# A change to a kernel

A Trainium2 kernel in Tile for eight cores. Each change is traced through the code before it is run; then its result is given, and at the end why.

## The inputs

From the reference program:

~~~python
kernel_name = 'mk_early_fusion_d1_tok_img1024_r4_a8685e'
~~~

The reference program's inputs, by name, type and shape, before any split over the cores:

~~~text
x: bfloat16 [8, 256, 64, 2]
txt: bfloat16 [8, 512, 256]
L0_tok_log_dt: bfloat16 [256]
L0_tok_inv_A_real: bfloat16 [256, 64]
L0_tok_A_imag: bfloat16 [256, 64]
L0_tok_B_ri: bfloat16 [256, 64, 2]
L0_attn_Wq: bfloat16 [256, 1024]
L0_attn_Wk: bfloat16 [256, 256]
L0_attn_Wv: bfloat16 [256, 256]
L0_attn_Wo: bfloat16 [1024, 256]
L0_ffn_Wr: bfloat16 [256, 8]
L0_ffn_br: bfloat16 [8]
L0_ffn_W1: bfloat16 [8, 256, 512]
L0_ffn_b1: bfloat16 [8, 512]
L0_ffn_W2: bfloat16 [8, 512, 256]
L0_ffn_b2: bfloat16 [8, 256]
~~~

## The kernel

This version passes the check below.

~~~python
import numpy as np
import concourse.bass as bass
import concourse.tile as tile
from concourse import mybir
F32 = mybir.dt.float32
F16 = mybir.dt.float16
BF16 = mybir.dt.bfloat16
ACT = mybir.ActivationFunctionType
ALU = mybir.AluOpType
GROUPS = [list(range(8))]
EPS = 1e-5
NTXT = 512
NTOK = 256
L = 768
def input_shard_spec():
    c = ("core_a", "core_b", "hbm")
    return {
        "x": (None, c, None, None),
        "txt": (c, None, None),
        "L0_tok_log_dt": (c,),
        "L0_tok_inv_A_real": (c, None),
        "L0_tok_A_imag": (c, None),
        "L0_tok_B_ri": (c, None, None),
    }
def rope_table():
    inv = 1.0 / 10000.0 ** (np.arange(0, 64, 2, dtype=np.float64) / 64)
    f = np.arange(L, dtype=np.float64)[None, :] * inv[:, None]
    cos, sin = np.cos(f), np.sin(f)
    c64 = np.concatenate([cos, cos], 0)
    s64 = np.concatenate([-sin, sin], 0)
    return np.stack([np.tile(c64, (2, 1)), np.tile(s64, (2, 1))], 1).astype(np.float16)
def kernel(tc, ins, outs):
    nc = tc.nc
    out = outs[0]
    PS = bass.MemoryType.PSUM
    pe, dve, act, pool = nc.tensor, nc.vector, nc.scalar, nc.gpsimd
    cs_d = nc.inline_tensor(rope_table(), name="rope_cs")
    idb_d = nc.inline_tensor(np.eye(128, dtype=np.float32), name="ident_f32")
    with (
        tc.tile_pool(name="w", bufs=1) as wp,
        tc.tile_pool(name="wk", bufs=2) as wk,
        tc.tile_pool(name="pp", bufs=1) as pp,
        tc.tile_pool(name="sh", bufs=1) as sh_pool,
        tc.tile_pool(name="ps_s", bufs=2, space=PS) as ps_s,
        tc.tile_pool(name="ps_o", bufs=2, space=PS) as ps_o,
        tc.tile_pool(name="ps_m", bufs=2, space=PS) as ps_m,
    ):
        act.preload_act_table_set("natural_log_exp_and_others")
        txt_sb = wp.tile([128, 4, 256], BF16, name="txt_sb")
        nc.sync.dma_start(txt_sb[:], ins["txt"][0].rearrange("(t p) d -> p t d", p=128))
        idf = wp.tile([128, 128], F32, name="idf")
        nc.scalar.dma_start(idf[:], idb_d[:])
        wqk = wp.tile([128, 2, 1280], BF16, name="wqk")
        nc.sync.dma_start(wqk[:, :, 1024:1280], ins["L0_attn_Wk"][:, :].rearrange("(k p) n -> p k n", p=128))
        wq_src = ins["L0_attn_Wq"][:, :].rearrange("(k p) (a s g d) -> p k a s g d", p=128, a=2, s=2, g=4)
        wq_dst = wqk[:, :, 0:1024].rearrange("p k (a g s d) -> p k a g s d", a=2, g=4, s=2)
        def load_wq(a):
            for s in range(2):
                for k in range(2):
                    nc.sync.dma_start(wq_dst[:, k, a, :, s, :], wq_src[:, k, a, s])
        load_wq(0)
        a32 = wp.tile([32, 2, 64], BF16, name="a32")
        b32 = wp.tile([32, 64, 2], BF16, name="b32")
        ldt = wp.tile([32, 1], BF16, name="ldt")
        nc.scalar.dma_start(ldt[:], ins["L0_tok_log_dt"][:].unsqueeze(1))
        nc.scalar.dma_start(a32[:, 0, :], ins["L0_tok_inv_A_real"][:, :])
        nc.sync.dma_start(a32[:, 1, :], ins["L0_tok_A_imag"][:, :])
        cs = wp.tile([128, 2, L], F16, name="cs")
        nc.sync.dma_start(cs[:], cs_d[:, :, :])
        nc.sync.dma_start(b32[:], ins["L0_tok_B_ri"][:, :, :])
        xs = wp.tile([128, 2, 64, 2], BF16, name="xs")
        nc.sync.dma_start(
            xs[:], ins["x"][:, :, :, :].rearrange("c h n r -> (c h) (n r)").rearrange("(t p) f -> p t f", p=128)
            .rearrange("p t (n r) -> p t n r", r=2)
        )
        wv = wp.tile([128, 2, 256], BF16, name="wv")
        nc.sync.dma_start(wv[:], ins["L0_attn_Wv"][:, :].rearrange("(k p) n -> p k n", p=128))
        load_wq(1)
        wo = wp.tile([128, 8, 256], BF16, name="wo")
        wr = wp.tile([128, 2, 8], BF16, name="wr")
        br = wp.tile([128, 8], BF16, name="br")
        b1r = wp.tile([32, 128], BF16, name="b1r")
        b2s = wp.tile([8, 256], BF16, name="b2s")
        w1 = wp.tile([128, 8, 2, 512], BF16, name="w1")
        w2 = wp.tile([128, 8, 4, 256], BF16, name="w2")
        def late_loads():
            nc.sync.dma_start(wo[:], ins["L0_attn_Wo"][:, :].rearrange("(k p) n -> p k n", p=128))
            nc.sync.dma_start(wr[:], ins["L0_ffn_Wr"][:, :].rearrange("(k p) n -> p k n", p=128))
            nc.sync.dma_start(br[:], ins["L0_ffn_br"][:].partition_broadcast(128))
            nc.sync.dma_start(b1r[:], ins["L0_ffn_b1"][:, :].rearrange("e (f p) -> (e f) p", p=128))
            nc.sync.dma_start(b2s[:], ins["L0_ffn_b2"][:, :])
        def load_experts(e, n):
            nc.sync.dma_start(w1[:, e:e + n], ins["L0_ffn_W1"][e:e + n].rearrange("e (k p) n -> p e k n", p=128))
            nc.sync.dma_start(w2[:, e:e + n], ins["L0_ffn_W2"][e:e + n].rearrange("e (k p) n -> p e k n", p=128))
        late_loads()
        for e in range(0, 8, 2):
            load_experts(e, 2)
        idh = wp.tile([128, 128], F16, name="idh")
        dve.tensor_copy(idh[:], idf[:])
        idb = wp.tile([128, 128], BF16, name="idb")
        dve.tensor_copy(idb[:], idf[:])
        wsw = wp.tile([128, 2, 1280], BF16, name="wsw")
        def swap_columns(c0, n):
            for kt in range(2):
                src = wqk[:, kt, c0:c0 + n].rearrange("p (h s d) -> p h s d", s=2, d=32)
                dst = wsw[:, kt, c0:c0 + n].rearrange("p (h s d) -> p h s d", s=2, d=32)
                for s in range(2):
                    dve.tensor_copy(dst[:, :, s, :], src[:, :, 1 - s, :])
        xnT = wp.tile([128, 2, L], F16, name="xnT")
        qT = wp.tile([128, 8, L], F16, name="qT")
        kT = wp.tile([128, 2, L], F16, name="kT")
        vt = wp.tile([128, 6, 4, 65], F16, name="vt")
        dve.memset(vt[:, :, :, 64:65], 1.0)
        xtok = wp.tile([128, 2, 256], F32, name="xtok")
        def copy(eng, dst, src):
            if eng is act:
                act.activation(dst, src, ACT.Copy)
            else:
                eng.tensor_copy(dst, src)
        def resid(t):
            return xtok[:, t, :] if t < 2 else txt_sb[:, t - 2, :]
        def layer_norm(srcs, dst, tag):
            n = len(srcs)
            mv = wk.tile([128, n, 2], F32, name="mv" + tag, tag="mv" + tag)
            for i, s in enumerate(srcs):
                st = wk.tile([128, 6], F32, name="st" + tag, tag="st")
                dve.bn_stats(st[:], s)
                dve.bn_aggr(mv[:, i, :], st[:])
            r = wk.tile([128, n], F32, name="rs" + tag, tag="rs" + tag)
            ve = wk.tile([128, n], F32, name="ve" + tag, tag="ve" + tag)
            dve.tensor_scalar(ve[:], mv[:, :, 1], EPS, None, op0=ALU.add)
            act.activation(r[:], ve[:], ACT.Ln)
            act.activation(r[:], r[:], ACT.Exp, scale=-0.5)
            nb = wk.tile([128, n], F32, name="nb" + tag, tag="nb" + tag)
            dve.scalar_tensor_tensor(nb[:], mv[:, :, 0], -1.0, r[:], op0=ALU.mult, op1=ALU.mult)
            for i, s in enumerate(srcs):
                if i % 2 == 0:
                    act.activation(dst[:, i, :], s, ACT.Identity, scale=r[:, i:i + 1], bias=nb[:, i:i + 1])
                else:
                    dve.tensor_scalar(dst[:, i, :], s, r[:, i:i + 1], nb[:, i:i + 1], op0=ALU.mult, op1=ALU.add)
        def transpose_x(xn, n, dstT, c0, eng):
            pt = ps_m.tile([128, 2, n, 128], F16, name="pt", tag="m")
            for i in range(n):
                for k in range(2):
                    pe.transpose(pt[:, k, i, :], xn[:, i, k * 128:(k + 1) * 128], idh[:])
            copy(eng, dstT[:, :, c0:c0 + 128 * n], pt[:].rearrange("p k a b -> p k (a b)"))
        def project(cols, dst, add_eng):
            n = cols[0][2]
            m = len(cols)
            c0 = cols[0][1]
            sh = [128, m, n]
            t = wk.tile([128, 2, m, n], F16, name="t_rope", tag="t_rope", bufs=3)
            for v, w in enumerate((wqk, wsw)):
                ps = ps_m.tile([128, m, n], F32, name="ps_q", tag="m")
                for i, (j, _, _) in enumerate(cols):
                    for k in range(2):
                        pe.matmul(ps[:, i, :], w[:, k, j * 128:(j + 1) * 128], xnT[:, k, c0:c0 + n],
                                  start=k == 0, stop=k == 1)
                dve.tensor_tensor(t[:, v], ps[:], cs[:, v:v + 1, c0:c0 + n].to_broadcast(sh), op=ALU.mult)
            return add_eng.tensor_tensor(dst, t[:, 0], t[:, 1], op=ALU.add)
        def project_v(t, eng):
            ps = ps_m.tile([128, 256], F32, name="ps_v", tag="m")
            for k in range(2):
                pe.matmul(ps[:], xnT[:, k, t * 128:(t + 1) * 128], wv[:, k, :], start=k == 0, stop=k == 1)
            copy(eng, vt[:, t, :, 0:64], ps[:].rearrange("p (v d) -> p v d", v=4))
        def scores(j, kt, c0):
            p = pp.tile([128, 2, 2, 256], BF16, name="p", tag="p", bufs=10)
            ps = ps_s.tile([128, 2, 2, 256], F32, name="ps_s", tag="s")
            kp = j // 4
            for i in range(2):
                for s in range(2):
                    pe.matmul(ps[:, s, i, :], kT[64 * s:64 * s + 64, kp, (kt + i) * 128:(kt + i + 1) * 128],
                              qT[64 * s:64 * s + 64, j, c0:c0 + 256], start=True, stop=True)
            act.activation(p[:], ps[:], ACT.Exp, scale=0.125)
            return p
        rinv = wp.tile([128, 6, 16], F32, name="rinv")
        on = wp.tile([128, 6, 16, 64], F16, name="on")
        part = wp.tile([128, 2, 8, 2, 2, 65], F32, name="part")
        def weigh(j, pt):
            kp = j // 4
            po = ps_o.tile([128, 2, 2, 65], F32, name="po", tag="o")
            n = len(pt) * 8
            i = 0
            for kt in pt:
                for d in range(2):
                    for s in range(2):
                        for q in range(2):
                            pe.matmul(po[:, s, q, :], pt[kt][:, s, d, q * 128:(q + 1) * 128], vt[:, kt + d, 2 * kp + s, :],
                                      start=i == 0, stop=i >= n - 4, skip_group_check=True)
                            i += 1
            return po
        def normalise(j, po, t0, eng):
            kp, g = divmod(j, 4)
            hv = rinv[:, t0:t0 + 2, 8 * kp:8 * kp + 8].rearrange("p t (s g) -> p s t g", g=4)[:, :, :, g]
            dve.reciprocal(hv, po[:, :, :, 64])
            ov = on[:, t0:t0 + 2, 8 * kp:8 * kp + 8, :].rearrange("p t (s g) d -> p s t g d", g=4)[:, :, :, g, :]
            eng.tensor_tensor(ov, po[:, :, :, 0:64], hv.unsqueeze(3).to_broadcast([128, 2, 2, 64]), op=ALU.mult)
        h2 = wp.tile([128, 6, 256], F32, name="h2")
        def out_proj(t):
            pt = ps_m.tile([128, 8, 128], F16, name="pt_o", tag="m")
            flat = on[:, t].rearrange("p h d -> p (h d)")
            for i in range(8):
                pe.transpose(pt[:, i, :], flat[:, i * 128:(i + 1) * 128], idh[:])
            oT = wk.tile([128, 8, 128], F16, name="oT", tag="oT")
            copy(act, oT[:], pt[:])
            ph = ps_m.tile([128, 256], F32, name="ps_h", tag="m")
            for i in range(8):
                pe.matmul(ph[:], oT[:, i, :], wo[:, i, :], start=i == 0, stop=i == 7)
            dve.tensor_tensor(h2[:, t, :], ph[:], resid(t), op=ALU.add)
        for h in range(2):
            xn_txt = wk.tile([128, 2, 256], F16, name="xn_txt", tag="xn")
            layer_norm([txt_sb[:, 2 * h + i, :] for i in range(2)], xn_txt, "a")
            transpose_x(xn_txt, 2, xnT, NTOK + 256 * h, dve)
        def project_k_txt(kp, eng):
            project([(8 + kp, NTOK, NTXT)], kT[:, kp:kp + 1, NTOK:L], eng)
        def project_q(j, c0, eng):
            return project([(j, c0, 256), (j + 1, c0, 256)], qT[:, j:j + 2, c0:c0 + 256], eng)
        swap_columns(1024, 256)
        project_k_txt(0, dve)
        swap_columns(0, 512)
        project_q(0, 256, dve)
        for t in range(2, 6):
            project_v(t, act)
        snd = wp.tile([128, 8, 2, 32], F32, name="snd")
        rcv = wp.tile([128, 8, 2, 32], F32, name="rcv")
        z = wk.tile([128, 2, 16], F32, name="z", bufs=1)
        s2 = wk.tile([128, 4, 16], F32, name="s2", bufs=1)
        Bs = wk.tile([128, 2, 1, 16], F32, name="Bs", bufs=1)
        C = wk.tile([128, 2, 8, 16], F16, name="C", bufs=1)
        E = wk.tile([128, 2, 4, 16], F32, name="E", bufs=1)
        BE = wk.tile([128, 2, 4, 16], F16, name="BE", bufs=1)
        W = sh_pool.tile([128, 2, 33, 16], F32, name="W", offset=0)
        T = sh_pool.tile([128, 2, 16, 16], F32, name="cT", offset=4224)
        U = sh_pool.tile([128, 2, 16, 16], F32, name="cU", offset=6272)
        Tp = sh_pool.tile([128, 2, 8, 16], F32, name="cTp", offset=20608)
        Up = sh_pool.tile([128, 2, 8, 16], F32, name="cUp", offset=21632)
        W16 = sh_pool.tile([128, 2, 16, 64], F16, name="W16", offset=8320)
        V16 = sh_pool.tile([128, 2, 33, 16], F16, name="V16", offset=22656)
        T16 = sh_pool.tile([128, 2, 32, 16], F16, name="T16", offset=12416)
        U16 = sh_pool.tile([128, 2, 32, 16], F16, name="U16", offset=14464)
        G16 = sh_pool.tile([128, 2, 4, 8, 16], F16, name="G16", offset=16512)
        def cmul(eng, dr, di, a, b, shape):
            m = shape[2]
            ar = a.to_broadcast(shape)
            t, u = (T16, U16) if a.dtype == F16 else (T, U) if eng is dve else (Tp, Up)
            t, u = t[:, :, 0:m, :], u[:, :, 0:m, :]
            eng.tensor_tensor(t, ar, b[:, 0:1].to_broadcast(shape), op=ALU.mult)
            eng.tensor_tensor(u, ar, b[:, 1:2].to_broadcast(shape), op=ALU.mult)
            eng.tensor_tensor(dr, t[:, 0], u[:, 1], op=ALU.subtract)
            eng.tensor_tensor(di, t[:, 1], u[:, 0], op=ALU.add)
        def tok_inputs():
            pr = ps_o.tile([128, 5, 16], F32, name="pr", tag="o")
            for hh in range(2):
                idc = idb[0:32, hh * 16:hh * 16 + 16]
                o = slice(hh * 64, hh * 64 + 64)
                pe.matmul(pr[o, 0, :], ldt[:].to_broadcast([32, 64]), idc, start=True, stop=True)
                pe.matmul(pr[o, 1, :], a32[:, 0, :], idc, start=True, stop=True)
                pe.matmul(pr[o, 2, :], a32[:, 1, :], idc, start=True, stop=True)
                pe.matmul(pr[o, 3, :], b32[:, :, 0], idc, start=True, stop=True)
                pe.matmul(pr[o, 4, :], b32[:, :, 1], idc, start=True, stop=True)
            pc = ps_o.tile([128, 2, 2, 64], F32, name="pc", tag="o")
            idv = idb[:].rearrange("p (c h j) -> p c h j", c=4, h=2)
            for hh in range(2):
                for r in range(2):
                    for t in range(2):
                        pe.matmul(pc[hh * 64:hh * 64 + 64, r, t, :], xs[:, t, :, r], idv[:, :, hh, :], start=True, stop=True)
            prs = wk.tile([128, 5, 16], F32, name="prs", bufs=1)
            act.activation(prs[:, 0:2], pr[:, 0:2, :], ACT.Exp)
            act.activation(prs[:, 2:5], pr[:, 2:5, :], ACT.Copy)
            act.activation(C[:], pc[:].rearrange("p r t (c j) -> p r (t c) j", j=16), ACT.Copy)
            dve.tensor_copy(Bs[:, :, 0, :], prs[:, 3:5, :])
            dve.scalar_tensor_tensor(z[:, 0, :], prs[:, 1, :], -0.5, prs[:, 0, :], op0=ALU.mult, op1=ALU.mult)
            dve.scalar_tensor_tensor(z[:, 1, :], prs[:, 2, :], 0.5, prs[:, 0, :], op0=ALU.mult, op1=ALU.mult)
        def tok_mobius():
            zz = wk.tile([128, 2, 16], F32, name="zz", bufs=1)
            dve.tensor_tensor(zz[:], z[:], z[:], op=ALU.mult)
            dve.tensor_tensor(s2[:, 0, :], zz[:, 0, :], zz[:, 1, :], op=ALU.add)
            dve.tensor_scalar(s2[:, 3, :], s2[:, 0, :], -1.0, 1.0, op0=ALU.mult, op1=ALU.add)
            dve.scalar_tensor_tensor(s2[:, 1, :], z[:, 0, :], -2.0, s2[:, 0, :], op0=ALU.mult, op1=ALU.add)
            dve.tensor_scalar(s2[:, 1, :], s2[:, 1, :], 1.0, None, op0=ALU.add)
            dve.reciprocal(s2[:, 2, :], s2[:, 1, :])
            pool.memset(W[:, 0, 0, :], 1.0)
            pool.memset(W[:, 1, 0, :], 0.0)
            dve.tensor_tensor(W[:, 0, 1, :], s2[:, 3, :], s2[:, 2, :], op=ALU.mult)
            dve.scalar_tensor_tensor(W[:, 1, 1, :], z[:, 1, :], 2.0, s2[:, 2, :], op0=ALU.mult, op1=ALU.mult)
        def tok_powers(m):
            cmul(pool if m < 16 else dve, W[:, 0, m + 1:2 * m + 1, :], W[:, 1, m + 1:2 * m + 1, :],
                 W[:, :, 1:m + 1, :], W[:, :, m:m + 1, :], [128, 2, m, 16])
        def tok_late_powers():
            pool.tensor_copy(E[:, :, 0, :], W[:, :, 0, :])
            cmul(pool, E[:, 0, 1:2, :], E[:, 1, 1:2, :], W[:, :, 32:33, :], W[:, :, 32:33, :], [128, 2, 1, 16])
            cmul(pool, E[:, 0, 2:3, :], E[:, 1, 2:3, :], E[:, :, 1:2, :], E[:, :, 1:2, :], [128, 2, 1, 16])
            cmul(pool, E[:, 0, 3:4, :], E[:, 1, 3:4, :], E[:, :, 1:2, :], E[:, :, 2:3, :], [128, 2, 1, 16])
            cmul(pool, BE[:, 0], BE[:, 1], E[:], Bs[:], [128, 2, 4, 16])
            act.activation(V16[:], W[:], ACT.Copy)
            for r in range(2):
                act.activation(W16[:, r, :, 0:33].rearrange("p j a -> p a j"), W[:, r], ACT.Copy)
        def tok_table():
            d = [W16[:, r, :, 33:64].rearrange("p j a -> p a j") for r in range(2)]
            cmul(dve, d[0], d[1], V16[:, :, 1:32, :], V16[:, :, 32:33, :], [128, 2, 31, 16])
        def tok_coeffs():
            sh = [128, 4, 8, 16]
            c = [C[:, r:r + 1].to_broadcast(sh) for r in range(2)]
            be = [BE[:, r].unsqueeze(2).to_broadcast(sh) for r in range(2)]
            t, u = (x[:].rearrange("p r (c k) j -> p (r c) k j", k=8)[:, 0:4] for x in (T16, U16))
            t2 = T16[:].rearrange("p r (c k) j -> p (r c) k j", k=8)[:, 4:8]
            u2 = U16[:].rearrange("p r (c k) j -> p (r c) k j", k=8)[:, 4:8]
            dve.tensor_tensor(t, c[0], be[0], op=ALU.mult)
            dve.tensor_tensor(u, c[1], be[1], op=ALU.mult)
            dve.tensor_tensor(G16[:, 0], t, u, op=ALU.subtract)
            dve.tensor_tensor(t2, c[0], be[1], op=ALU.mult)
            dve.tensor_tensor(u2, c[1], be[0], op=ALU.mult)
            dve.scalar_tensor_tensor(G16[:, 1], t2, -1.0, u2, op0=ALU.mult, op1=ALU.subtract)
        kps = []
        def tok_kernel(part):
            if not kps:
                kps.extend(p.tile([128, 16, 2, 8], F32, name="kps", tag=t) for p, t in ((ps_o, "o"), (ps_m, "m")))
            for j in range(4 * part, 4 * part + 4):
                for bh in range(2):
                    for r in range(2):
                        for hh in range(2):
                            h = slice(hh * 64, hh * 64 + 64)
                            rhs = G16[h, r, :, :, j].rearrange("p (k b) c -> p k b c", b=2)[:, :, bh, :]
                            pe.matmul(kps[hh][bh * 64:bh * 64 + 64, j], W16[h, r, j, :], rhs, start=r == 0, stop=r == 1)
        def tok_send():
            for hh in range(2):
                act.activation(snd[:, :, :, hh * 16:hh * 16 + 16].rearrange("p c k j -> p j k c"), kps[hh][:], ACT.Copy, scale=2.0)
            with tc.collective(replica_groups=GROUPS, shared_outs=[rcv[:]], sems=1) as cc:
                inc = cc.remote_dma_broadcast_einops(
                    rcv[:].rearrange("p c k h -> p c (k h)"), snd[:].rearrange("p c k h -> p c (k h)"),
                    remote_sem=cc.sems[0], rearrange="R P S F -> S P R F")
                cc.wait_inc(cc.sems[0], inc, acquire=[rcv[:]])
        b1T = wp.tile([128, 8, 4], F32, name="b1T")
        def ffn_setup():
            pb1 = ps_m.tile([128, 32], F32, name="pb1", tag="m")
            pe.matmul(pb1[:], b1r[:], idb[0:32, 0:32], start=True, stop=True)
            dve.tensor_copy(b1T[:].rearrange("p e f -> p (e f)"), pb1[:])
        x2T = wp.tile([128, 2, L], F16, name="x2T")
        gate = wp.tile([128, 6, 8], F32, name="gate")
        acc = h2
        def norm2(t0, nt):
            xn = wk.tile([128, 2, 256], F16, name="xn2", tag="xn2")
            layer_norm([h2[:, t0 + i, :] for i in range(nt)], xn, "c%d" % nt)
            transpose_x(xn, nt, x2T, t0 * 128, dve)
        def route(t0, nt):
            pl = ps_m.tile([128, 4, 8], F32, name="pl", tag="m")
            lg = wk.tile([128, 4, 8], F32, name="lg", tag="lg")
            m8 = wk.tile([128, 4, 8], F32, name="m8", tag="m8")
            for i in range(nt):
                for k in range(2):
                    pe.matmul(pl[:, i, :], x2T[:, k, (t0 + i) * 128:(t0 + i + 1) * 128], wr[:, k, :], start=k == 0, stop=k == 1)
            dve.tensor_tensor(lg[:, 0:nt], pl[:, 0:nt], br[:].unsqueeze(1).to_broadcast([128, nt, 8]), op=ALU.add)
            for i in range(nt):
                dve.max(m8[:, i, :], lg[:, i, :])
            sh = [128, nt, 8]
            keep = wk.tile([128, 4, 8], F32, name="keep", tag="keep")
            ex = wk.tile([128, 4, 8], F32, name="ex", tag="ex")
            dve.tensor_tensor(keep[:, 0:nt], lg[:, 0:nt], m8[:, 0:nt, 1:2].to_broadcast(sh), op=ALU.is_ge)
            dve.tensor_tensor(ex[:, 0:nt], lg[:, 0:nt], m8[:, 0:nt, 0:1].to_broadcast(sh), op=ALU.subtract)
            act.activation(ex[:, 0:nt], ex[:, 0:nt], ACT.Exp)
            dve.tensor_tensor(ex[:, 0:nt], ex[:, 0:nt], keep[:, 0:nt], op=ALU.mult)
            sm = wk.tile([128, 4], F32, name="sm", tag="sm")
            dve.reduce_sum(sm[:, 0:nt], ex[:, 0:nt], axis=mybir.AxisListType.X)
            dve.reciprocal(sm[:, 0:nt], sm[:, 0:nt])
            dve.tensor_tensor(gate[:, t0:t0 + nt, :], ex[:, 0:nt], sm[:, 0:nt].unsqueeze(2).to_broadcast(sh), op=ALU.mult)
        def bias2(t0, nt):
            g16 = wk.tile([128, 4, 8], F16, name="g16", tag="g16")
            dve.tensor_copy(g16[:, 0:nt], gate[:, t0:t0 + nt, :])
            pg = ps_m.tile([8, 4, 128], F16, name="pg", tag="m")
            for i in range(nt):
                pe.transpose(pg[:, i, :], g16[:, i, :], idh[:])
            gT = wk.tile([8, 4, 128], F16, name="gT", tag="gT")
            dve.tensor_copy(gT[:, 0:nt], pg[:, 0:nt])
            for i in range(0, nt, 2):
                pa = ps_m.tile([128, 2, 256], F32, name="pa", tag="m")
                for q in range(2):
                    pe.matmul(pa[:, q, :], gT[:, i + q, :], b2s[:], start=True, stop=True)
                dve.tensor_tensor(acc[:, t0 + i:t0 + i + 2, :], pa[:], h2[:, t0 + i:t0 + i + 2, :], op=ALU.add)
        res = wp.tile([128, 6, 256], BF16, name="res")
        def relu(eng, dst, src, b):
            if eng is act:
                act.activation(dst, src, ACT.Relu, bias=b)
            else:
                dve.tensor_scalar(dst, src, b, 0.0, op0=ALU.add, op1=ALU.max)
        def expert_in(e, t0, hT, engs, wide):
            if wide:
                pw = ps_s.tile([128, 4, 256], F32, name="pw", tag="s")
            for f2 in range(2):
                ph = pw[:, 2 * f2:2 * f2 + 2, :] if wide else ps_m.tile([128, 2, 256], F32, name="ph", tag="m")[:]
                for f in range(2):
                    for k in range(2):
                        c = (2 * f2 + f) * 128
                        pe.matmul(ph[:, f, :], w1[:, e, k, c:c + 128], x2T[:, k, t0 * 128:t0 * 128 + 256],
                                  start=k == 0, stop=k == 1)
                for f in range(2):
                    relu(engs[f2], hT[:, 2 * f2 + f, :], ph[:, f, :], b1T[:, e, 2 * f2 + f:2 * f2 + f + 1])
        def expert_out(e, t0, hT):
            py = ps_o.tile([128, 2, 256], F32, name="py", tag="o")
            for q in range(2):
                for f in range(4):
                    pe.matmul(py[:, q, :], hT[:, f, q * 128:(q + 1) * 128], w2[:, e, f, :], start=f == 0, stop=f == 3)
            for q in range(2):
                t = t0 + q
                dst = acc[:, t, :] if e < 7 else res[:, t, :]
                dve.scalar_tensor_tensor(dst, py[:, q, :], gate[:, t, e:e + 1], acc[:, t, :], op0=ALU.mult, op1=ALU.add)
        def ffn_steps(t0, wide):
            tiles = {}
            def enter(e):
                tiles[e] = wk.tile([128, 4, 256], BF16, name="hT", tag="hT", bufs=3)
                expert_in(e, t0, tiles[e], [act, dve], wide)
            def step(e):
                if e + 1 < 8:
                    enter(e + 1)
                expert_out(e, t0, tiles[e])
            def start():
                norm2(t0, 2)
                enter(0)
                route(t0, 2)
            def second():
                enter(1)
                bias2(t0, 2)
                expert_out(0, t0, tiles[0])
            steps = [lambda: out_proj(t0), lambda: out_proj(t0 + 1), start, second]
            steps += [lambda e=e: step(e) for e in range(1, 8)]
            steps.append(lambda: send(t0 // 2))
            return steps
        land = [sh_pool.tile([128, 8, 512], BF16, name="land%d" % i, offset=8192 * i) for i in range(3)]
        def send(i):
            src = res[:, 2 * i:2 * i + 2, :].rearrange("p t d -> p (t d)")
            with tc.collective(replica_groups=GROUPS, shared_outs=[land[i][:]], sems=1) as cc:
                inc = cc.remote_dma_broadcast_einops(land[i][:], src, remote_sem=cc.sems[0], repeat="R p f -> S p R f")
                cc.wait_inc(cc.sems[0], inc, acquire=[land[i][:]])
            for q in range(2):
                t = 2 * i + q
                nc.sync.dma_start(out[:, t * 128:(t + 1) * 128, :].rearrange("c p d -> p c d"),
                                  land[i][:, :, q * 256:(q + 1) * 256])
        def weave(units, steps):
            done = 0
            for i, u in enumerate(units):
                u()
                want = min(len(steps), -(-len(steps) * (i + 1) // (len(units) * 3 // 4)))
                while done < want:
                    steps[done]()
                    done += 1
        def image_tokens():
            pt = ps_m.tile([128, 2, 256], F32, name="pt_tok", tag="m")
            rcl = wp.tile([128, 2, 8, 32], F32, name="rcl")
            dve.tensor_copy(rcl[:].rearrange("p k c h -> p c k h"), rcv[:])
            for t in range(2):
                for k in range(2):
                    pe.transpose(pt[:, t, k * 128:(k + 1) * 128],
                                 rcl[:, k, 4 * t:4 * t + 4, :].rearrange("p c h -> p (c h)"), idf[:])
            dve.tensor_copy(xtok[:], pt[:])
            xn_tok = wk.tile([128, 2, 256], F16, name="xn_tok", tag="xn")
            layer_norm([xtok[:, i, :] for i in range(2)], xn_tok, "b")
            transpose_x(xn_tok, 2, xnT, 0, dve)
            project([(8, 0, 256), (9, 0, 256)], kT[:, 0:2, 0:256], dve)
            for t in range(2):
                project_v(t, dve)
        def text_block(b, steps):
            P = {}
            def finish(j):
                po = weigh(j, {kt: P[j, kt] for kt in (2, 4)})
                dve.tensor_copy(part[:, b, j], po[:])
            def u(j, kt):
                P[j, kt] = scores(j, kt, 256 + 256 * b)
                if kt == 4 and j:
                    finish(j - 1)
            weave([lambda j=j, kt=kt: u(j, kt) for j in range(8) for kt in (2, 4)], steps)
            finish(7)
        def image_key_block(b, steps):
            P = {}
            def finish(j):
                po = weigh(j, {0: P[j]})
                dve.tensor_tensor(part[:, b, j], po[:], part[:, b, j], op=ALU.add)
                normalise(j, part[:, b, j], 2 + 2 * b, pool)
            def u(j):
                P[j] = scores(j, 0, 256 + 256 * b)
                if j:
                    finish(j - 1)
            weave([lambda j=j: u(j) for j in range(8)], steps)
            finish(7)
        def image_query_block(steps):
            P = {}
            def finish(j):
                normalise(j, weigh(j, {kt: P[j, kt] for kt in (2, 4, 0)}), 0, dve)
            def u(j, kt):
                P[j, kt] = scores(j, kt, 0)
                if kt == 4 and j:
                    finish(j - 1)
            weave([lambda j=j, kt=kt: u(j, kt) for j in range(8) for kt in (2, 4, 0)], steps)
            finish(7)
        def q6():
            project_q(6, 256, dve)
        tok_inputs()
        tok_mobius()
        for m in (1, 2, 4, 8):
            tok_powers(m)
        project_q(2, 256, dve)
        project_k_txt(1, dve)
        swap_columns(512, 512)
        text_block(0, [
            lambda: tok_powers(16), lambda: project_q(4, 256, dve), tok_late_powers, tok_table, q6, tok_coeffs,
            *(lambda i=i: tok_kernel(i) for i in range(4)), tok_send, lambda: None, lambda: project_q(0, 512, pool), lambda: None])
        text_block(1, [lambda j=j: project_q(j, 512, pool) for j in (2, 4, 6)] + [ffn_setup, image_tokens]
                   + [lambda: None] * 5)
        image_key_block(0, [lambda j=j: project_q(j, 0, pool) for j in range(0, 8, 2)])
        sa, sb, sc = ffn_steps(2, False), ffn_steps(4, False), ffn_steps(0, True)
        image_key_block(1, sa[:6])
        image_query_block(sa[6:] + sb[:6])
        sc[0]()
        sb[6]()
        sc[1]()
        sb[7]()
        sb[8]()
        sc[2]()
        for f in sb[9:] + sc[3:]:
            f()
~~~

## The check

Each version is built for the chip and then run in the instruction-level simulator with its race detector on. The run must end, and the outputs must be finite and agree with the reference within bounds. A version can fail by a data race, a semaphore race, a deadlock, NaN or inf, wrong values, a read of memory that it has not written, or a refusal by the build. The simulator fills memory that was never written with NaN and refuses most reads of bytes that still belong to an earlier tile. Tile gives a tile its slot at its first write; tiles of one tag take their slots in the order in which the code first writes them, while other ready work may be reordered; a deadlock over slots is found when the kernel is built.

## Change 1, to the kernel above

~~~diff
--- before.py
+++ after.py
@@ -2,6 +2,8 @@
 import concourse.bass as bass
 import concourse.tile as tile
 from concourse import mybir
+from concourse.libnrt import PhysicalAddress, logical_to_physical_core_id
+from concourse.replica_groups import get_dma_mask_from_physical
 F32 = mybir.dt.float32
 F16 = mybir.dt.float16
 BF16 = mybir.dt.bfloat16
@@ -425,11 +427,20 @@
             steps.append(lambda: send(t0 // 2))
             return steps
         land = [sh_pool.tile([128, 8, 512], BF16, name="land%d" % i, offset=8192 * i) for i in range(3)]
+        for l in land:
+            pool.memset(l[:], 0.0)
         def send(i):
             src = res[:, 2 * i:2 * i + 2, :].rearrange("p t d -> p (t d)")
             with tc.collective(replica_groups=GROUPS, shared_outs=[land[i][:]], sems=1) as cc:
-                inc = cc.remote_dma_broadcast_einops(land[i][:], src, remote_sem=cc.sems[0], repeat="R p f -> S p R f")
-                cc.wait_inc(cc.sems[0], inc, acquire=[land[i][:]])
+                for arm in tc.SwitchCoreId([mybir.EngineType.Pool]):
+                    rank = arm.logical % 8
+                    phys = [logical_to_physical_core_id(arm.logical - rank + r, arm.node_id_4) for r in range(8)]
+                    root = PhysicalAddress.from_phys(phys[0], node_id=arm.node_id_4)
+                    cc.remote_dma(land[i][:, rank, :], src, remote_sem=cc.sems[0], pid=root.pnc, routing_id=root.rid,
+                                  dma_engine_mask=get_dma_mask_from_physical(arm.pa.phys, phys[0]))
+                    if rank == 0:
+                        n = sum(bin(get_dma_mask_from_physical(p, phys[0])).count("1") for p in phys)
+                        cc.wait_inc(cc.sems[0], n, acquire=[land[i][:]])
             for q in range(2):
                 t = 2 * i + q
                 nc.sync.dma_start(out[:, t * 128:(t + 1) * 128, :].rearrange("c p d -> p c d"),
~~~

### Trace

1. The diff, hunk by hunk.
 - Imports: `PhysicalAddress`, `logical_to_physical_core_id` and `get_dma_mask_from_physical` are added. No memory is touched.
 - After `land = [...]`: `pool.memset(l[:], 0.0)` is traced for three tiles of `sh_pool`, at offsets 0, 8192 and 16384.
 - In `send(i)`: the broadcast gives way to a per-core `cc.remote_dma` from `res` into `land[i][:, rank, :]` on physical core `phys[0]`. The wait on `cc.sems[0]` now stands only in the arm with `rank == 0`, with a count `n` summed from eight masks. The output DMAs are unchanged.

2. The imports. `logical_to_physical_core_id` and `get_dma_mask_from_physical` are called with cores, `PhysicalAddress.from_phys` with a node id. Their bodies are not printed, so nothing is concluded about their return values.

3. Sizes of the memset tiles. `land[i]` is `[128, 8, 512]` BF16, so 8 × 512 × 2 = 8192 bytes per partition. `land[0]` holds bytes 0 to 8191, `land[1]` 8192 to 16383, `land[2]` 16384 to 24575. GpSimd writes SBUF here, not PSUM, and BF16 zero is an ordinary memset, so the operand is legal.

4. The other tenants of `sh_pool`.
 - `W`, offset 0: 2·33·16·4 = 4224 bytes, ends at 4224.
 - `cT`, 4224: 2·16·16·4 = 2048, ends at 6272. `cU`, 6272, ends at 8320.
 - `W16`, 8320: 2·16·64·2 = 4096, ends at 12416.
 - `T16`, 12416, and `U16`, 14464: 2048 each, end at 16512.
 - `G16`, 16512: 2·4·8·16·2 = 2048, ends at 18560.
 - `cTp`, 20608, and `cUp`, 21632: 1024 each, end at 22656. `V16`, 22656: 2112, ends at 24768.
 `W`, `cT` and part of `cU` therefore lie in `land[0]`; the tail of `cU`, `W16`, `T16` and most of `U16` in `land[1]`; the tail of `U16`, `G16`, `cTp`, `cUp` and most of `V16` in `land[2]`. The pool deliberately reuses one region for two phases.

5. Does the time order of the two phases survive? Before the change, the first write of `land[i]` is in `send(i)`, traced from `steps.append(lambda: send(t0 // 2))`, long after `tok_send`. The first writes of `W` and the rest come from `tok_mobius()` onward, so the scan tiles are finished before any `land` tile takes its bytes. After the change, the loop `for l in land:` runs where `land` is defined. That is ahead of the call `tok_inputs()` and of `tok_mobius()`, whose `pool.memset(W[:, 0, 0, :], 1.0)` is the first write of `W`. In code order `land` now comes first.

6. When do the `land` bytes come free again? A tile takes its slot at its first write, now the memset, and is released after its last accessor. For `land[0]` that accessor is the DMA `nc.sync.dma_start(out[...], land[i][:, :, ...])` in `send(0)`. `send(0)` is the last step of `sc = ffn_steps(0, True)`, the last list run. For `land[1]` and `land[2]` it is the output DMA of `send(1)` and `send(2)`.

7. What do those sends need? Follow `send(0)` backwards. `res[:, 0:2]` is written by `expert_out(7, 0, ...)`, which needs `acc = h2`, from `out_proj(0)` and `out_proj(1)`. They add `resid(t)`, which for t < 2 is `xtok`. `xtok` is copied from `pt` in `image_tokens()`, which reads `rcv`. `rcv` is filled by `tok_send()` from `snd`, from `kps`, from matmuls on `W16` and `G16`. Columns 0 to 32 of `W16` are an ACT copy of `W`. So `land[0]`'s release requires `W` to have been written, and `W` needs bytes 0 to 4223 that `land[0]` holds. The circle is closed: `W` after `land[0]`, `land[0]`'s last reader after `W`.

8. Do the other sends escape the circle? `send(1)` serves tokens 2 and 3, whose attention includes `image_key_block`, hence `kT[:, :, 0:256]` from `image_tokens()`, hence `W16` inside `land[1]`. `send(2)` likewise reaches `G16` inside `land[2]`. Each of the three tiles closes a circle of its own.

9. Could reordering start `W` before the memsets? The memsets depend on no input and are traced ahead of the Pool memsets of `W`, on the same engine, so with an idle Pool they are ready first. Letting `W` go first would require holding back ready, earlier-traced work. The old text's first write of `land` came later; nothing in the new text names such an order.

10. Could the overlap be let through instead of waited for, with W simply overwriting the zeros? The passing version relies on `sh_pool` giving shared bytes to tiles in turn, and no semaphore of the kernel's own orders `land` after the scan tiles. An overlap let through would also leave scan data in `land` on the seven non-root cores, whose output DMAs read all eight slabs. That branch ends badly too, as wrong values or a refused read, but needs the allocator to ignore a live tile.

11. The send itself. Each core writes slab `rank`, `[128, 512]`, from `src` `[128, 512]`; the shapes match. All eight target core 0. On ranks 1 to 7 no slab arrives, so their `land` would hold only zeros and their `out` would be zeros. Whether every core's output is compared is not printed. The old broadcast filled every core, so wrong values stand as a second suspicion, behind the build.

12. The wait. `n` sums set bits of eight masks, one increment per participating engine in its reckoning. The Trainium skill's DMA page says each participating engine posts its own +1 to the semaphore, which makes the form plausible. The remote variant's count lies in builder code that is absent, so the point is left there.

13. Weighing. The slot circle of steps 5 to 8 is present in all three tiles and is met while scheduling, before a byte is moved. Zeros on seven cores come only if the build survives. The forecast is a deadlock found when the kernel is built: the scan tiles wait for `land` bytes whose release waits on the scan.

Verdict before the run: it deadlocks (chance of passing: 4 in 100).

### Result

The version deadlocked.

~~~text
concourse.bass_interp.DeadlockException: Deadlock detected!
Tile W_280 (needed by I-334, InstMemset from kernel.py::284) is waiting for a slot of tag 'offset=0 bytes=4224 bufs=1 align_bytes=32' of pool 'sh' (bufs=1); live tiles on the bytes of that tag's free slots: land0_294.
Tile p_801 (needed by I-807, InstActivation from kernel.py::176) is waiting for a slot of tag 'p' (without tag= or offset=, a tile's tag is its name) of pool 'pp' (bufs=10); all of that tag's slots are held by p_484, p_497, p_556, p_627, p_684, p_698, p_723, p_744, p_769, p_776.
If the tiles on a line above must be live at the same time, raise bufs= for their tag or give some of them another tag.
If tiles on the same bytes must be live at the same time, give one of them other bytes, for example with offset= or a larger ring window.
Core 0, ins I-338, InstTensorTensor from kernel.py::249 deadlocked waiting for instruction I-336, InstTensorTensor from kernel.py::286 to complete in instruction I-338
Core 0, ins I-338, InstTensorTensor from kernel.py::249 deadlocked waiting for instruction I-337, InstTensorScalarPtr from kernel.py::287 to complete in instruction I-338
Core 0, ins I-339, InstTensorTensor from kernel.py::250 deadlocked waiting for instruction I-336, InstTensorTensor from kernel.py::286 to complete in instruction I-339
Core 0, ins I-339, InstTensorTensor from kernel.py::250 deadlocked waiting for instruction I-337, InstTensorScalarPtr from kernel.py::287 to complete in instruction I-339
Core 0, ins I-340, InstTensorTensor from kernel.py::251 deadlocked waiting for instruction I-339, InstTensorTensor from kernel.py::250 to complete in instruction I-340
Core 0, ins I-340, InstTensorTensor from kernel.py::251 deadlocked waiting for instruction I-338, InstTensorTensor from kernel.py::249 to complete in instruction I-340
Core 0, ins I-341, InstTensorTensor from kernel.py::252 deadlocked waiting for instruction I-339, InstTensorTensor from kernel.py::250 to complete in instruction I-341
[cut]
~~~

## Trying a fix

Steps 5 to 7 found this fault: W_280, 4224 bytes at offset 0, wanted by the memset I-334, waits for land0_294, zeroed early and released only after send(0). The p_801 line likely follows from it. Zeroing must move into send(i), before its collective.

~~~diff
--- before.py
+++ after.py
@@ -428,8 +428,7 @@
             return steps
         land = [sh_pool.tile([128, 8, 512], BF16, name="land%d" % i, offset=8192 * i) for i in range(3)]
-        for l in land:
-            pool.memset(l[:], 0.0)
         def send(i):
             src = res[:, 2 * i:2 * i + 2, :].rearrange("p t d -> p (t d)")
+            pool.memset(land[i][:], 0.0)
             with tc.collective(replica_groups=GROUPS, shared_outs=[land[i][:]], sems=1) as cc:
                 for arm in tc.SwitchCoreId([mybir.EngineType.Pool]):
~~~

Each land tile is now first written after the scan tiles, so the circle opens in all three. The memset precedes the collective that names the tile in shared_outs, which should keep peers from writing before it ends. Bytes stay the same. The hidden risks are the count n, whose engine reckoning is not printed, and zeros in out on cores 1 to 7 if every core is compared. These leave the pass somewhat more likely than not. Chance of passing: 60 in 100.

The patched version failed with a semaphore race.

~~~text
concourse.bass_interp.WorkerRaceCondition: Worker process crashed during simulation: 3 (exit code 1)
Worker 3 raised bass_rust.SemaphoreRace: Pool (I-1987) waits for semaphore $255 monotonic_255 >= 32, which can be met by core 1 (I-1977) (incremented it to 18), core 4 (I-1977) (incremented it to 20), core 5 (I-1977) (incremented it to 22), core 3 (I-1977) (incremented it to 24), core 6 (I-1977) (incremented it to 26), core 2 (I-1977) (incremented it to 28), core 0 (I-1977) (incremented it to 30), core 7 (I-1977) (incremented it to 32) and also by core 4 (I-1977) (incremented it to 20), core 5 (I-1977) (incremented it to 22), core 3 (I-1977) (incremented it to 24), core 6 (I-1977) (incremented [cut]
~~~

### A second try, on top of the first

The slot deadlock of the first try is gone; a second fault that it hid now shows. Core 2's Pool wait I-1987 wants 32 on $255. Eight I-1977 steps of 2 carry it from 16 to 32, yet a second set begins at core 4 with 20, so core 1's 18 can be replaced. The text is cut before the replacement, likely a ready signal of the next send. The change sends data only to core 0, and seven cores receive nothing in a send, so nothing shows them that core 2 passed its wait before they signal again. With the broadcast, each core's data told its peers so. A repair must order later signals or have none. One gather of all six tiles, after the last expert, leaves no later collective and keeps the count n for one DMA per core.

~~~diff
--- before.py
+++ after.py
@@ -425,24 +425,24 @@
             steps = [lambda: out_proj(t0), lambda: out_proj(t0 + 1), start, second]
             steps += [lambda e=e: step(e) for e in range(1, 8)]
-            steps.append(lambda: send(t0 // 2))
+            if t0 == 0:
+                steps.append(send)
             return steps
-        land = [sh_pool.tile([128, 8, 512], BF16, name="land%d" % i, offset=8192 * i) for i in range(3)]
-        def send(i):
-            src = res[:, 2 * i:2 * i + 2, :].rearrange("p t d -> p (t d)")
-            pool.memset(land[i][:], 0.0)
-            with tc.collective(replica_groups=GROUPS, shared_outs=[land[i][:]], sems=1) as cc:
+        land = sh_pool.tile([128, 8, 1536], BF16, name="land", offset=0)
+        def send():
+            src = res[:].rearrange("p t d -> p (t d)")
+            pool.memset(land[:], 0.0)
+            with tc.collective(replica_groups=GROUPS, shared_outs=[land[:]], sems=1) as cc:
                 for arm in tc.SwitchCoreId([mybir.EngineType.Pool]):
                     rank = arm.logical % 8
                     phys = [logical_to_physical_core_id(arm.logical - rank + r, arm.node_id_4) for r in range(8)]
                     root = PhysicalAddress.from_phys(phys[0], node_id=arm.node_id_4)
-                    cc.remote_dma(land[i][:, rank, :], src, remote_sem=cc.sems[0], pid=root.pnc, routing_id=root.rid,
+                    cc.remote_dma(land[:, rank, :], src, remote_sem=cc.sems[0], pid=root.pnc, routing_id=root.rid,
                                   dma_engine_mask=get_dma_mask_from_physical(arm.pa.phys, phys[0]))
                     if rank == 0:
                         n = sum(bin(get_dma_mask_from_physical(p, phys[0])).count("1") for p in phys)
-                        cc.wait_inc(cc.sems[0], n, acquire=[land[i][:]])
-            for q in range(2):
-                t = 2 * i + q
+                        cc.wait_inc(cc.sems[0], n, acquire=[land[:]])
+            for t in range(6):
                 nc.sync.dma_start(out[:, t * 128:(t + 1) * 128, :].rearrange("c p d -> p c d"),
-                                  land[i][:, :, q * 256:(q + 1) * 256])
+                                  land[:, :, t * 256:(t + 1) * 256])
         def weave(units, steps):
             done = 0
~~~

Only tok_send and one gather remain, so no third round of signals can stand in for an I-1977 step. The tile takes 8 × 1536 × 2 = 24576 bytes, the same span as the three before, and res is complete when sc ends. The count n of the remote DMA is still unproved, and so are the zeros in out on seven cores; a race between tok_send and the gather is less likely. Together they keep the chance near even. Chance of passing: 56 in 100.

The patched version passed the check.

The run confirms that one gather after the last expert passes the check, count n included; it was not run on a chip. The patch cures both faults but over-orders: the gathers of tiles 2 to 5 lose their overlap with later experts. "must move into send(i)" is too strong: after `image_tokens` would do. "A repair must order later signals or have none" omits separate semaphores. "receive nothing in a send" should read no slab. The replacing signal was a guess, because the message is cut before it; the pass with no later collective agrees with it but does not name it.

## Why change 1 failed

The rule that decides the deadlock is the check section's: a tile gets its slot at its first write. Of tiles placed by offset that overlap, Tile keeps the first writes in program order, each waiting for the last use of the tiles written earlier on its bytes. Before the change, `land` was first written in `send`, after the last reads of the scan tiles.

The second fault has its own rule. For a wait for at least a count, an increment from another core that it did not count is safe only if it is ordered after the wait, or after the increments that the wait counted. `cc.wait_inc` only declares a count and holds no engine here, so it is not the Pool wait I-1987, which is likely the collective's own wait for the ready signals. With the broadcast, every core got each peer's slab, sent after that peer's own wait, and likely had it before giving its own next ready signal; the code that would order this is not printed. The gather gives slabs to core 0 alone, so that order is lost between sends.

On a chip. The build stops while the instructions are being ordered, so no program exists and nothing reaches a chip.

The trace in hindsight. Steps 5 to 7 decided it. The sizes in steps 3 and 4 recount correctly. Step 9 weighed the scheduler's choice; the order of first writes is kept, and the message, with `land0_294` live, agrees. Step 10's overlap branch did not occur. Step 11's zeros on ranks 1 to 7 stand in the patched version too: it still sends to `phys[0]` alone and it passed, so they were no failure under this check, and the pass does not show that `out` on those cores is right. Step 12 rested on left-out code; the patched version keeps the same formula for `n`. Step 8's "tokens 2 and 3" are token tiles of 128 tokens each. The circles of `land[1]` and `land[2]` in that step are not named by the message. The trace stopped at the build and did not follow the ready signals between one send and the next, where the second fault lay.

To carry over. When a new early write is added to a tile whose pool bytes are shared by offset with another phase, check whether its last reader depends on the tiles that must take those bytes afterwards. When a broadcast becomes a gather to one core, check also what still orders the other cores' next signals.
